# A change to a kernel

A Trainium2 kernel in raw Bass. Each change is traced through the code before it is run; then its result is given, and at the end why.

## The inputs

From the reference program:

~~~python
kernel_name = 'mk_cond_resid_d4_seqx_r8_2f5918'
~~~

The reference program's inputs, by name, type and shape:

~~~text
x: float32 [32, 32, 256]
itok_Bx257_0_4111: int32 [32, 257]
itok_B_37_3939: int32 [32]
itok_B_1_198: int32 [32]
itok_B_0_7: int32 [32]
fside_8xS_0: float32 [8, 32]
L0_cond_Wq: float32 [256, 256]
L0_cond_Wk: float32 [128, 256]
L0_cond_Wv: float32 [128, 256]
L0_cond_Wo: float32 [256, 256]
L0_cond_q_norm_scale: float32 [32]
L0_cond_k_norm_scale: float32 [32]
L0_cond_k_blocks: float32 [4112, 4, 16, 32]
L0_cond_v_blocks: float32 [4112, 4, 16, 32]
L1_cond_weights: float32 [200, 32, 32]
L2_cond_weights: float32 [8, 32, 32]
L3_cond_Wg: float32 [256, 1024]
L3_cond_Wu: float32 [256, 1024]
L3_cond_Wd: float32 [1024, 256]
L3_cond_Ag: float32 [8, 256, 16]
L3_cond_Bg: float32 [8, 16, 1024]
L3_cond_Au: float32 [8, 256, 16]
L3_cond_Bu: float32 [8, 16, 1024]
L3_cond_Ad: float32 [8, 1024, 16]
L3_cond_Bd: float32 [8, 16, 256]
~~~

## The kernel

This version passes the check below. Parts that the changes do not touch are left out, as marked.

~~~python
from contextlib import ExitStack
import concourse.bass as bass
import numpy as np
from concourse import mybir
F32 = mybir.dt.float32
F16 = mybir.dt.float16
F32R = mybir.dt.float32r
I32 = mybir.dt.int32
ALU = mybir.AluOpType
ACT = mybir.ActivationFunctionType
AX = mybir.AxisListType
P = 128
B, T, D = 32, 32, 256
H, G, HD = 8, 4, 32
GS = H // G
HALF = HD // 2
BLOCK, WINDOW = 16, 128
NBLK = 257
CACHE_BLOCKS = 16 * NBLK
GB = P // T
NG = B // GB
NPAIR = NG // 2
KD = D // P
SPAN = WINDOW + T
OLD = 9
SLOTS = 11
WIDTH = SLOTS * BLOCK
BT = 8
NT = B // BT
# ... lines 30 to 33 left out
NW = B * WS
# ... lines 35 to 41 left out
NF = FF // P
NR = 128
# ... lines 44 to 52 left out
def layout(fields):
    at, where = 0, {}
# ... lines 55 to 64 left out
def tables():
# ... lines 66 to 80 left out
    half = np.arange(HALF, dtype=np.float32) / np.float32(HALF)
# ... lines 82 to 97 left out
    put(c, C32, "group", s == (g % NG) * GB + g // NG)
    j, o = np.arange(WIDTH)[None, :] // BLOCK, np.arange(WIDTH)[None, :] % BLOCK
    put(c, C32, "own", (np.minimum(j, OLD - 1) * BT + s % BT) * BLOCK + o + TILE_AT[s // BT % 2])
# ... lines 101 to 107 stand in the diff
     ("wo", 0), "gate4", ("mix", 0), "up4", "gate5", "up5", ("kt", 1),
# ... lines 109 to 130 stand in the diff
VK_BANKS = (1, 2, 3, 4)
# ... lines 132 to 139 stand in the diff
    ctx = ExitStack()
    with ctx:
        def sb(name, shape, dt=F32):
            return ctx.enter_context(nc.sbuf_tensor(name, shape, dt))
# ... lines 144 to 154 left out
        table_rows = nc.dram_tensor("table_rows", (2 * TILE_ROWS + NEW_ROWS, KV), F32, kind="Internal").ap()
        mix_rows = nc.dram_tensor("mix_rows", (2, B, T * T), F32, kind="Internal").ap()
        k128 = sb("k128", [P, C128_N])
# ... lines 158 to 164 stand in the diff
            return k96[:, C96[name][0]:C96[name][1]]
        def c3(name):
            return k32[:, C32[name][0]:C32[name][1]]
        ident = c1("ident")
        (gu_raw,), (gu_low,) = share([("gu_raw", [P, 2 * KD, FF], F32)], [("gu_low", [P, 2 * KD, FF], F32R)])
# ... lines 170 to 179 left out
        (mix_raw,), (first_t,), (d_high,) = share(
            [("mix_raw", [B, 2, T * T], F32)], [("first_t", [P, NG, P], F32)], [("d_high", [P, NF * D], F32R)])
        (wq_raw, wk_raw, wv_raw, w_vkq), (b_high,) = share(
            [("wq_raw", [P, 2, D], F32), ("wk_raw", [P, D], F32), ("wv_raw", [P, D], F32),
             ("w_vkq", [P, KD, 512], F32)],
            [("b_high", [NR, 2 * FF], F32R)])
        (wo_raw,), (ad_high,) = share([("wo_raw", [P, 2, GS, G * HD], F32)], [("ad_high", [P, NF * NR], F32R)])
        a_high = sb("a_high", [P, 2 * KD * NR], F32R)
        bd_high = sb("bd_high", [NR, D], F32R)
        w_o = sb("w_o", [P, GS, D])
# ... lines 190 to 222 left out
        adapt = sb("adapt", [NR, B])
# ... lines 224 to 252 left out
        alive = sb("alive", [NW, BLOCK], F16)
        blk_diag = sb("blk_diag", [B, SLOTS, B])
        later_same = sb("later_same", [NW, NW], F16)
        same = sb("same", [NW, SLOTS, NT, BT], F16)
        moved_by = sb("moved_by", [B, WIDTH])
        rows = sb("rows", [B, WIDTH])
# ... lines 259 to 263 left out
        bias = sb("bias", [P, NG])
        R = range(2)
# ... lines 266 to 270 left out
        mask = (sb("mask0", [P, GB, SPAN]), mask1)
        prob = (sb("prob0", [P, GB, 2, SPAN]), prob1)
        p_near = (sb("p_near0", [P, 2 * P]), p_near1)
        prob_near = (sb("prob_near0", [P, 2, GB, T]), prob_near1)
        o_t = (sb("o_t0", [P, GS, GB, T]), o_t1)
        def twin(n):
            return int(n == 1)
        top = [sb(f"top{r}", [P, GB * 2]) for r in R]
        ntop = [sb(f"ntop{r}", [P, GB * 2]) for r in R]
        den = [sb(f"den{r}", [P, GB * 2]) for r in R]
        rden = [sb(f"rden{r}", [P, GB * 2]) for r in R]
# ... lines 282 to 304 left out
        psum = ctx.enter_context(nc.psum_tensor("bank", [P, 8, 512], F32))
        bank = [psum[:, n, :] for n in range(8)]
# ... lines 307 to 316 left out
        wq_in = sem("wq_in")
        wo_in = sem("wo_in")
# ... lines 319 to 330 left out
        k_out = [sem(f"k_out{t}") for t in range(NT)]
        v_out = [sem(f"v_out{t}") for t in range(NT)]
# ... lines 333 to 335 left out
        w_psum = sem("w_psum")
        w_ready = sem("w_ready")
        arg_ready = sem("arg_ready")
        sin_ready = sem("sin_ready")
# ... lines 340 to 343 left out
        k_used = sem("k_used")
# ... lines 345 to 358 left out
        alive_ready = sem("alive_ready")
        bdiag_ready = sem("bdiag_ready")
        brow_psum = sem("brow_psum")
        same_ready = sem("same_ready")
        rows_psum = sem("rows_psum")
# ... lines 364 to 366 left out
        mix_in = sem("mix_in")
        mix_eye = sem("mix_eye")
# ... lines 369 to 377 left out
        firstt_ready = sem("firstt_ready")
        mixer_psum = sem("mixer_psum")
        mixer_ready = sem("mixer_ready")
# ... lines 381 to 384 left out
        top_ready = sem("top_ready")
        ntop_ready = sem("ntop_ready")
        exp_ready = sem("exp_ready")
        rden_ready = sem("rden_ready")
        prob_ready = sem("prob_ready")
# ... lines 390 to 397 left out
        x1_ready = sem("x1_ready")
        mix_psum = sem("mix_psum")
        x3_ready = sem("x3_ready")
# ... lines 401 to 422 left out
        def over(ap, axis, n):
            ap = ap.unsqueeze(axis)
            shape = list(ap.shape)
            shape[axis] = n
            return ap.broadcast_to(shape)
# ... lines 428 to 433 left out
        def small(name, rows=P):
            at = SMALL[name]
# ... lines 436 to 443 left out
        def _(sp):
            sp.dma_start(len_i[:, 0:1], lens.rearrange("(b o) -> b o", o=1)).then_inc(lens_in, 16)
            sp.dma_start(k96[:, :], c96).then_inc(k96_in, 16)
            sp.dma_start(k128[:, 0:C128["hide"][0]], c128[:, 0:C128["hide"][0]]).then_inc(k128_in, 16)
            sp.dma_start(wk_raw[:, :], Wk).then_inc(wvk_in, 16)
            sp.dma_start(wv_raw[:, :], Wv).then_inc(wvk_in, 16)
# ... lines 450 to 460 stand in the diff
                    for g in range(G):
                        lo = int(TILE_AT[t % 2])
                        sp.dma_start(table_rows[lo:lo + TILE_ROWS, at + g * HD:at + (g + 1) * HD].rearrange(
                            "(p o) d -> p o d", o=BLOCK),
                            raw[:, g * BLOCK * HD:(g + 1) * BLOCK * HD].rearrange("p (o d) -> p o d", d=HD)
                        ).then_inc(out_sem[t], 16)
            def new_rows(half):
                sp.wait_ge(v_ready, 2 * half + 2)
                sp.wait_ge(k_ready, half + 1)
# ... lines 470 to 472 left out
            def mix_blocks():
                sp.wait_ge(mix_out, 32)
                for n, block in enumerate((first_bd, second_bd)):
                    for s in range(GB):
                        sp.dma_start(block[s * T:(s + 1) * T, :, s * T:(s + 1) * T],
                                     mix_rows[n, :, :].rearrange("(g s) (c d) -> s c g d", s=GB, d=T)[s]
                                     ).then_inc(mix_back, 16)
            def gate_up(name, src, a, c):
                sp.dma_start(gu_raw[:, a * KD:(a + 1) * KD, c], src.rearrange("(k p) f -> p k f", p=P)[:, :, c]
                             ).then_inc(w_in[name], 16)
# ... lines 483 to 488 stand in the diff
            for a, src in enumerate((Ag, Au)):
                for k in range(KD):
                    at = (a * KD + k) * NR
                    sp.dma_start(a_raw[:, at:at + NR].rearrange("p (n r) -> p n r", r=RANK),
                                 src[:, k * P:(k + 1) * P, :].rearrange("n p r -> p n r")).then_inc(w_in["a"], 16)
            gate_up("g0", Wg, 0, lower)
            sp.wait_ge(zero_set, 2)
            mix_blocks()
            for a, src in enumerate((Bg, Bu)):
# ... lines 498 to 504 stand in the diff
            for half in range(2):
                sp.dma_start(d_raw[:, half * half_d:(half + 1) * half_d].rearrange("p (k d) -> p k d", k=NF // 2),
                             Wd[half * FF // 2:(half + 1) * FF // 2, :].rearrange("(k p) f -> p k f", p=P)
                             ).then_inc(w_in[f"d{half}"], 16)
            sp.wait_ge(ssum_ready, SUMS)
# ... lines 510 to 512 left out
            sp.dma_start(bd_raw[:, :], Bd.rearrange("n r f -> (n r) f")).then_inc(w_in["bd"], 16)
            for t in range(2, NT):
                for r in R:
                    sp.wait_ge(kv_in[r], 16 * (GB + 1) * 2)
                scatter_rows(t)
            def store(m):
                for r in R:
                    sp.wait_ge(y_ready, 2 * m + r + 1)
# ... lines 521 to 525 left out
            sp.wait_ge(y_out, 16 * NG)
        LOADS = {name: {"a": 2 * KD, "ad": NF}.get(name, 1) for name in SPLITS}
        @block.gpsimd
        def _(pool):
            pool.memset(ones[:, :], 1.0).then_inc(ones_set, 1)
            pool.memset(first_bd[:, :, :], 0.0).then_inc(zero_set, 1)
            pool.memset(second_bd[:, :, :], 0.0).then_inc(zero_set, 1)
            def load_blocks(t):
                for dst, src, seen, done in ((k_raw, kb, k_out, k_in), (v_raw, vb, v_out, v_in)):
                    if t:
                        pool.wait_ge(seen[t - 1], 16 * G)
                    pool.indirect_dma_start(dst, None, src.rearrange("n g o d -> n (g o d)"),
                                            bass.IndirectOffsetOnAxis(ap=blk_i[0:BK, t:t + 1], axis=0)).then_inc(done, 16)
            pool.wait_ge(blk_ready, 1)
            load_blocks(0)
            pool.wait_ge(cond_in, 16)
            pool.wait_ge(subj_in, 16)
            for n, (w, i) in enumerate(((w1, cond_i), (w2, subj_i))):
                pool.indirect_dma_start(mix_raw[:, n, :], None, w.rearrange("n c d -> n (c d)"),
# ... lines 545 to 551 stand in the diff
                pool.wait_ge(k_out[t], 16 * G)
                pool.wait_ge(v_out[t], 16 * G)
                pool.wait_ge(new_out, 32)
# ... lines 555 to 564 left out
            def normalise(n, r):
                for half in range(2):
                    pool.wait_ge(rden_ready, 2 * n + half + 1)
                    s = slice(2 * half, 2 * half + 2)
                    v = prob[twin(n)][:, s, :, 0:P].rearrange("p s c i -> p (s c) i")
                    scale = rden[r][:, 4 * half:4 * half + 4]
                    pool.tensor_tensor(v, v, over(scale, 2, P), ALU.mult).then_inc(prob_ready, 1)
                    pool.tensor_tensor(prob_near[twin(n)][:, :, s, :].rearrange("p c s i -> p s c i"),
                                       prob[twin(n)][:, s, :, P:SPAN],
                                       over(scale.rearrange("p (s c) -> p s c", c=2), 3, T),
# ... lines 575 to 580 stand in the diff
                        load_blocks(step[1])
                    elif step[0] == "gather":
                        if m + 2 < NPAIR:
# ... lines 584 to 590 stand in the diff
        @block.scalar
        def _(act):
            act.dma_start(tab_i[:, :], table).then_inc(tab_in, 16)
# ... lines 594 to 597 left out
            act.dma_start(subj_i[:, :], subj.rearrange("(b o) -> b o", o=1)).then_inc(subj_in, 16)
            act.dma_start(cond_i[:, :], cond.rearrange("(b o) -> b o", o=1)).then_inc(cond_in, 16)
            def take_xt(half, k):
                act.wait_ge(xt_psum, 2 * half + k + 1)
# ... lines 602 to 608 stand in the diff
                for k in range(KD):
                    take_xt(half, k)
            act.wait_ge(arg_ready, 1)
            act.activation(trig[:, :, :, :].rearrange("p a g f -> p (a g f)"),
                           rest[:, :, :, :].rearrange("p a g f -> p (a g f)"), ACT.Sin).then_inc(sin_ready, 1)
            def take_vk(i):
# ... lines 615 to 619 left out
                act.copy(new_kv[:, 2 * i:2 * i + 2, KH:KV], src[:, :, 0:KH]).then_inc(v_ready, 1)
            def square_q(i):
                act.wait_ge(q_psum, i + 1)
                act.wait_ge(ssum_ready, i + 1)
                act.activation(sq[i % 2][:, :], bank[Q_BANKS[i]][:, :], ACT.Square).then_inc(sq_ready, 1)
            def root(at, lo, hi):
                act.wait_ge(meansq_ready, at)
                act.activation(rms[:, lo:hi], meansq[:, lo:hi], ACT.Sqrt).then_inc(rms_ready, 1)
            def take_qt(i):
                act.wait_ge(qt_psum, i + 1)
                src = bank[QT_BANKS[i]][:, :].rearrange("p (n s c) -> p (n s) c", n=2, s=GB)
                for c in range(2):
# ... lines 632 to 640 stand in the diff
                                bank[6][:, :].rearrange("p (k g h d) -> p k g h d", k=KD, g=G, h=GS)[:, :, :, h, :])
            last.then_inc(w_ready, 1)
# ... lines 643 to 657 stand in the diff
                    if n == 1:
# ... lines 659 to 666 stand in the diff
                            last = act.activation(v, v, ACT.Exp, bias=ntop[r][:, j:j + 1], scale=qscale[:, n, j:j + 1],
                                                  accum_out=den[r][:, j:j + 1])
                        last.then_inc(exp_ready, 1)
                elif stage == "pt0":
                    act.wait_ge(pfar_psum, 2 * n + 1)
                    act.copy(p_far[r][:, 0:2, :].rearrange("p s c -> p (s c)"), b[2][:, :]).then_inc(pfar0_ready, 1)
                elif stage == "pv":
                    act.wait_ge(o_psum, n + 1)
                    act.copy(o_t[twin(n)][:, :, :, :].rearrange("p h s t -> p s h t"), heads(b)).then_inc(o_ready, 1)
                elif stage == "mix":
                    act.wait_ge(mix_psum, n + 1)
                    act.wait_ge(bias_ready, 1)
                    act.activation(xs[:, n, :], b[2][:, 0:D], ACT.Identity, bias=bias[:, n:n + 1]).then_inc(x3_ready, 1)
# ... lines 680 to 683 left out
            def take_high(name):
                act.wait_ge(w_in[name], 16 * LOADS[name])
                act.copy(WEIGHTS[name][1], WEIGHTS[name][0]).then_inc(high_ready, 1)
            def h_high_part(m, f):
                act.wait_ge(hf_ready, NF * m + f + 1)
                act.copy(h_high[:, f, :], hf[f % 2][:, :]).then_inc(hhigh_ready, 1)
            def ffn(piece, m):
                if piece == "adapt":
                    act.wait_ge(lowraw_ready, m + 1)
                    act.copy(low_high[:, :], low_raw[:, :]).then_inc(lowhigh_ready, 1)
                if piece.startswith("up"):
                    f = int(piece[2:])
                    act.wait_ge(gu_psum, NF * m + f + 1)
                    act.activation(th[f % 3][:, :], FFN_BANKS[f % 3][:, 0:PAIR_TOK], ACT.Tanh,
                                   scale=0.5).then_inc(tanh_ready, 1)
# ... lines 699 to 701 left out
                    h_high_part(m, NF - 1)
                elif piece == "down_lora1":
# ... lines 704 to 710 stand in the diff
                    elif step[0] in ("split", "high"):
                        take_high(step[1])
                    elif step[0] == "prod":
                        act.wait_ge(mixer_psum, step[1] + 1)
                        act.copy(mixer[:, 4 * step[1]:4 * step[1] + 4, :].rearrange("p g c -> p (g c)"),
                                 bank[MIX_BANKS[step[1]][1]][:, :]).then_inc(mixer_ready, 1)
# ... lines 717 to 723 stand in the diff
            for piece in FFN_PIECES:
                ffn(piece, NPAIR - 1)
        @block.vector
        def _(dve):
# ... lines 728 to 741 left out
            dve.tensor_scalar(diag_len[:, :], c3("eye32"), len_f[:, 0:1], None, ALU.mult).then_inc(pos_ready, 1)
# ... lines 743 to 754 left out
            dve.tensor_copy(blk_i[:, :], small("slots", BP)).then_inc(blk_ready, 1)
            then(dve.tensor_copy(wblk_f[:, :], small("writer", NW)[:, 0:1]))
# ... lines 757 to 763 left out
            dve.scalar_tensor_tensor(later_same[:, :], wblk_rows, wblk_f[:, 0:1], c9("later"), ALU.is_equal, ALU.mult
                                     ).then_inc(later_ready, 1)
            dve.wait_ge(k128_in, 16)
            dve.tensor_scalar(thresh[:, :], small("lens"), -BIG, BIG * WINDOW, ALU.mult, ALU.add)
            then(dve.scalar_tensor_tensor(angle[:, :, :], over(small("pos"), 2, HALF), c1("tok"),
                                          over(c1("freq"), 1, NG), ALU.add, ALU.mult))
# ... lines 770 to 779 left out
            dve.tensor_scalar(r2[:, 1, :], r2[:, 1, :], -float(np.pi / 2), None, ALU.add).then_inc(arg_ready, 1)
# ... lines 781 to 783 left out
            dve.scalar_tensor_tensor(alive[:, :], later_writes, 0.0, written[:, :], ALU.is_equal, ALU.mult
                                     ).then_inc(alive_ready, 1)
# ... lines 786 to 791 left out
            dve.tensor_scalar(diag_subj[:, :], c3("eye32"), subj_f[:, 0:1], None, ALU.mult).then_inc(scale_ready, 1)
            dve.wait_ge(brow_psum, 1)
            dve.tensor_scalar(same[:, :, :, :].rearrange("w j t b -> w (j t b)"), blk_rows, wblk_f[:, 0:1], None,
                              ALU.is_equal).then_inc(same_ready, 1)
            def rope_table(n):
                for a, (dst, t) in enumerate(((rope_c, 1), (rope_s, 0))):
                    scale = small("scale")[:, a * 2 * HD:(a + 1) * 2 * HD].rearrange("p (n d) -> p n d", n=2)[:, n, :]
                    last = dve.tensor_tensor(dst[:, n, :, :].rearrange("p g (a f) -> p g a f", a=2),
                                             over(trig[:, t, :, :], 2, 2),
                                             over(scale.rearrange("p (a f) -> p a f", a=2), 1, NG), ALU.mult)
                then(last)
            dve.wait_ge(scale_psum, 1)
            dve.wait_ge(sin_ready, 1)
            dve.tensor_scalar(adapt[:, :], small("subj"), c1("adapter"), None, ALU.is_equal)
# ... lines 806 to 814 left out
            def k_products(i):
                dve.wait_ge(v_ready, i + 1)
                n = slice(2 * i % KHALF, 2 * i % KHALF + 2)
                products(by_head(k_sin[i // 2][:, n, :], G), by_head(k_cos[i // 2][:, n, :], G),
                         by_head(bank[VK_BANKS[i]][:, :].rearrange("p (t c) -> p t c", t=2)[:, :, KH:KV], G), 0,
                         slice(2 * i, 2 * i + 2), G).then_inc(k_used, 1)
# ... lines 821 to 828 left out
            def k_finish(j):
                lo, hi = 16 * j, 16 * (j + 1)
                sum_squares(j, 2 * j + 2, lo)
                mean_squares(j + 1, lo, hi)
                dve.wait_ge(k_used, 2 * j + 2)
                k3 = k_sin[j][:, :, :].rearrange("p t c -> p (t c)")
                then(dve.tensor_tensor(k3, k3, k_cos[j][:, :, :].rearrange("p t c -> p (t c)"), ALU.add))
                dve.wait_ge(rms_ready, j + 1)
                then(dve.reciprocal(rstd[:, lo:hi], rms[:, lo:hi]))
# ... lines 838 to 852 stand in the diff
            then(dve.scalar_tensor_tensor(moved_by[:, :], won, 0.0, moved_by[:, :], ALU.is_gt, ALU.mult))
            then(dve.tensor_tensor(rows[:, :], moved_by[:, :], own, ALU.add))
            width = WIDTH
            for k in (3, 2, 1, 0):
                width -= 1 << k
                last = dve.copy_predicated(rows[:, 0:width], over(bits[:, k], 1, width), rows[:, 1 << k:width + (1 << k)])
# ... lines 859 to 866 stand in the diff
                dve.wait_ge(q_psum, NPAIR)
                groups = slice(2 * i, 2 * i + 2)
                products(by_head(q_sin[:, groups, :], H), by_head(q_cos[:, groups, :], H),
                         by_head(bank[Q_BANKS[i]][:, :].rearrange("p (t c) -> p t c", t=2), H), 1, groups, H
# ... lines 871 to 902 left out
            def attention(stage, n, r, b, pair):
                first = isinstance(pair, int) and pair == 0
# ... lines 905 to 911 left out
                elif stage == "scores":
                    dve.wait_ge(mask_ready, n + 1)
                    for half in range(2):
                        dve.wait_ge(scores_psum, 2 * n + half + 1)
                        dve.nop(nofuse=True)
                        for j in range(4 * half, 4 * half + 4):
                            s = (j // 2) % 2
                            last = dve.tensor_tensor_reduce(
                                prob[twin(n)][:, j // 2, j % 2, :], b[(2, 0)[half] + j % 2][:, s * SPAN:(s + 1) * SPAN],
                                mask[twin(n)][:, j // 2, :], 1.0, -3.0e38, ALU.add, ALU.max, top[r][:, j:j + 1])
                        last.then_inc(top_ready, 1)
                        dve.wait_ge(top_ready, 2 * n + half + 1)
# ... lines 924 to 929 stand in the diff
                        q = slice(4 * half, 4 * half + 4)
                        dve.reciprocal(rden[r][:, q], den[r][:, q]).then_inc(rden_ready, 1)
                elif stage == "pt1":
# ... lines 933 to 936 left out
                    dve.tensor_copy(p_near[twin(n)][:, :], b[0][:, 0:2 * P]).then_inc(pnear_ready, 1)
                elif stage == "wo":
                    dve.wait_ge(wo_psum, n + 1)
                    dve.tensor_tensor(xs[:, n, :], b[0][:, 0:D], xs[:, n, :], ALU.add).then_inc(x1_ready, 1)
# ... lines 941 to 948 left out
            def h_whole(m, f):
                b = FFN_BANKS[f % 3]
                at = NF * m + f + 1
                dve.wait_ge(tanh_ready, at)
                dve.scalar_tensor_tensor(gs[f % 2][:, :], th[f % 3][:, :], 1.0, b[:, 0:PAIR_TOK], ALU.add,
                                         ALU.mult).then_inc(gs_ready, 1)
                dve.wait_ge(gs_ready, at)
                dve.scalar_tensor_tensor(hf[f % 2][:, :], b[:, PAIR_TOK:], 0.5, gs[f % 2][:, :], ALU.mult,
                                         ALU.mult).then_inc(hf_ready, 1)
            def ffn(piece, m):
# ... lines 959 to 985 left out
                elif piece == "tail2":
                    for r in R:
                        dve.wait_ge(down_psum, 2 * m + r + 1)
                        dve.wait_ge(x3_ready, 2 * m + r + 1)
# ... lines 990 to 996 stand in the diff
                    elif step[0] == "mask":
                        if 2 * m + 2 + step[1] < NG:
                            make_mask(2 * m + 2 + step[1])
                    elif step[0] == "first":
                        dve.wait_ge(firstt_psum, step[1] + 1)
                        dve.tensor_copy(first_t[:, 4 * step[1]:4 * step[1] + 4, :].rearrange("p g c -> p (g c)"),
                                        bank[MIX_BANKS[step[1]][0]][:, :]).then_inc(firstt_ready, 1)
                    elif step[0] in ("split", "low"):
                        take_low(step[1])
                    elif step[0] in STAGES:
                        stage, r = step
                        attention(stage, 2 * m + 2 + r, r, HIGH_BANKS if first_pair and r else LOW_BANKS, pair)
            def take_low(name):
# ... lines 1010 to 1016 stand in the diff
            for piece in FFN_PIECES:
                ffn(piece, NPAIR - 1)
        @block.tensor
        def _(pe):
# ... lines 1021 to 1027 left out
            pe.matmul(small("slots", BP), own_blk[:, :, :].rearrange("s j b -> s (j b)"), c3("tile"), start=True, stop=True)
# ... lines 1029 to 1039 left out
            last.then_inc(w_psum, 1)
# ... lines 1041 to 1056 left out
            def project_vk(i):
                pe.wait_ge(xt_ready, 2 + 2 * (i // 2))
                project(i, VK_BANKS[i], slice(0, KV), vk_psum)
            def project_q(i):
                if i >= 2:
                    pe.wait_ge(k_used, i - 1)
                project(i, Q_BANKS[i], slice(KV, 512), q_psum)
            def turn_q(i):
                if i == 0:
                    pe.wait_ge(k_used, 4)
                pe.wait_ge(q_used, i + 1)
                for n in range(2):
                    for h in range(GS):
                        dst = bank[QT_BANKS[i]][:, n * GS * P:(n + 1) * GS * P].rearrange(
                            "p (s h t) -> p h s t", s=GB, h=GS)[:, h, :, :]
                        for k, part in enumerate((q_cos, q_sin)):
                            last = pe.matmul(dst, part[:, 2 * i + n, h * KH:(h + 1) * KH], ident, start=(k == 0),
                                             stop=(k == 1))
                last.then_inc(qt_psum, 1)
            pe.wait_ge(w_ready, 1)
            project_vk(0)
            pe.wait_ge(scale_ready, 1)
# ... lines 1079 to 1094 stand in the diff
                at = SMALL["rows"][1] + j * BLOCK
# ... lines 1096 to 1109 stand in the diff
            pe.transpose(bank[0][:, at:at + B], rows[:, 0:P], ident[0:B, 0:B])
            for s in range(GB):
# ... lines 1112 to 1117 stand in the diff
            for s in range(GB):
                last = pe.matmul(bank[0][s * T:(s + 1) * T, at:at + NG], side_b[:, :], c3("group")[:, s * NG:(s + 1) * NG],
# ... lines 1120 to 1125 left out
            at = SMALL["qscale"][1:]
            for q in range(2 * GS):
                e, h = q // GS, q % GS
                last = pe.matmul(bank[0][q * T:(q + 1) * T, at[0]:at[1]], c1("eye"),
                                 q_spread[:, h, e, :, :, :].rearrange("p n s c -> p (n s c)"), start=True, stop=True,
# ... lines 1131 to 1149 stand in the diff
                last.then_inc(mixer_psum, 1)
            def attention(stage, n, r, b, pair):
                first = isinstance(pair, int) and pair == 0
                if stage == "kt":
                    pe.wait_ge(kv_in[r], (pair + 1) * (GB + 1) * 16)
                    if first and r == 0:
# ... lines 1156 to 1160 left out
                    elif first:
                        pe.wait_ge(qt_ready, 3)
# ... lines 1163 to 1170 stand in the diff
                        pe.transpose(b[0][:, s * P:(s + 1) * P], far[r][:, s, 0:G * HD], ident)
                    pe.transpose(b[1][:, 0:P], near[r][:, 0:G * HD], ident).then_inc(kt_psum, 1)
                elif stage == "scores":
                    pe.wait_ge(far_kt_ready, n + 1)
                    pe.wait_ge(near_kt_ready, n + 1)
                    if first and r == 0:
                        pe.wait_ge(qt_ready, 1)
                    elif first:
                        pe.wait_ge(qt_ready, NPAIR)
# ... lines 1180 to 1187 stand in the diff
                        for s in range(2):
                            for c in range(2):
                                q = slice(64 * c, 64 * c + 64)
                                last = pe.matmul(b[(2, 0)[half] + c][:, s * SPAN:(s + 1) * SPAN],
                                                 q_bd[q, n, 2 * half + s, :, :, :].rearrange("p c h t -> p (c h t)"),
                                                 k_t[twin(n)][q, 2 * half + s, :], start=True, stop=True)
                        last.then_inc(scores_psum, 1)
# ... lines 1195 to 1200 stand in the diff
                    last.then_inc(pfar_psum, 1)
                    if half:
                        pe.wait_ge(prob_ready, 4 * n + 4)
                        for c in range(2):
                            last = pe.transpose(b[0][:, c * P:(c + 1) * P],
                                                prob_near[twin(n)][:, c, :, :].rearrange("p s i -> p (s i)"), ident)
                        last.then_inc(pnear_psum, 1)
                elif stage == "pv":
                    pe.wait_ge(pfar0_ready, n + 1)
                    pe.wait_ge(pfar1_ready, n + 1)
                    if first and r == 0:
                        pe.wait_ge(mixer_ready, 1)
# ... lines 1213 to 1234 left out
                elif stage == "mix":
                    pe.wait_ge(x1_ready, n + 1)
                    pe.wait_ge(mixer_ready, n // 4 + 1)
                    pe.matmul(b[2][:, 0:D], mixer[:, n, :], xs[:, n, :],
                              start=True, stop=True).then_inc(mix_psum, 1)
                elif stage == "xt":
                    pe.wait_ge(x3_ready, n + 1)
                    if not first and r == 0:
                        pe.wait_ge(top_ready, 2 * n + 4)
# ... lines 1244 to 1254 left out
            def ffn(piece, m):
# ... lines 1256 to 1265 left out
                elif piece.startswith("gate") or piece.startswith("up"):
                    a = int(piece.startswith("up"))
                    f = int(piece[-1])
                    if piece == "gate0":
# ... lines 1270 to 1274 left out
                        if isinstance(m, int) and m == 0:
                            pe.wait_ge(split_ready, SPLITS.index("b0") + 1)
# ... lines 1277 to 1307 left out
                        down(r, k)
            def down(r, k):
# ... lines 1310 to 1316 stand in the diff
                    elif step[0] == "use":
                        pe.wait_ge(split_ready, SPLITS.index(step[1]) + 1)
                    elif step[0] == "first":
                        turn_first(step[1])
                    elif step[0] == "prod":
                        compose(step[1])
# ... lines 1323 to 1329 stand in the diff
            for piece in FFN_PIECES:
                ffn(piece, NPAIR - 1)
NAMES = [("x", "x"), ("itok_Bx257_0_4111", "table"), ("itok_B_37_3939", "lens"), ("itok_B_1_198", "cond"),
         ("itok_B_0_7", "subj"), ("fside_8xS_0", "side"), ("L0_cond_Wq", "Wq"), ("L0_cond_Wk", "Wk"),
         ("L0_cond_Wv", "Wv"), ("L0_cond_Wo", "Wo"), ("L0_cond_q_norm_scale", "qs"), ("L0_cond_k_norm_scale", "ks"),
# ... lines 1335 to 1354 left out
~~~

## The check

Each version is built for the chip and then run in the instruction-level simulator with its race detector on. The run must end, and the outputs must be finite and agree with the reference within bounds. A version can fail by a data race, a semaphore race, a deadlock, NaN or inf, wrong values, a read of memory that it has not written, or a refusal by the build. The simulator fills memory that was never written with NaN and refuses most reads of bytes that still belong to an earlier tile.

## Change 1, to the kernel above

~~~diff
--- before.py
+++ after.py
@@ -101,7 +101,7 @@
     return a, b, c
 FFN_PIECES = (["lora", "adapt"] + [f"{k}{f}" for f in range(NF) for k in ("gate", "up")]
               + ["down00", "down01", "down10", "down11", "down_lora0", "down_lora1", "tail0", "tail1", "tail2"])
-STAGES = ["kt", "scores", "den", "pt0", "pt1", "pv", "wo", "mix", "xt", "xf"]
+STAGES = ["kt", "exp0", "exp1", "norm0", "norm1", "scores", "den", "pt0", "pt1", "pv", "wo", "mix", "xt", "xf"]
 LOOP_ORDER = (
     [("kt", 0), "lora", "adapt", ("scores", 0), ("mask", 1), "gate0", ("den", 0), "up0", "gate1", "up1",
      ("pt0", 0), "gate2", ("pt1", 0), "up2", "gate3", ("pv", 0), ("gather", 0), "up3",
@@ -109,22 +109,27 @@
      "gate6", "up6", ("scores", 1), ("mask", 2), "gate7", ("den", 1), "up7", ("xt", 0), ("xf", 0), "down00", "down01", ("pt0", 1),
      "down10", ("pt1", 1), "down11", "down_lora0", ("pv", 1), ("gather", 1),
      "down_lora1", ("wo", 1), "tail0", ("mix", 1), "tail1", ("xt", 1), "tail2", ("xf", 1)])
-START_ORDER = (
-    [("mask", 0), ("kt", 0), ("scores", 0), ("mask", 1), ("kt", 1), ("den", 0), ("high", "a"), ("high", "g0"),
-     ("scores", 1), ("first", 0), ("pt0", 0), ("prod", 0), ("pt1", 0), ("den", 1), ("gather", 0), ("gather", 1), ("load", 2),
-     ("low", "a"), ("low", "g0"), ("pv", 0), ("pt0", 1), ("wo", 0), ("high", "b0"), ("pt1", 1), ("mix", 0), ("pv", 1),
-     ("xt", 0), ("xf", 0), ("low", "b0"), ("wo", 1), ("high", "u0"), ("low", "u0"), ("mix", 1), ("xt", 1), ("xf", 1),
-     ("high", "b1")])
+START_PE = [("kt", 0), ("scores", 0), ("first", 0), ("kt", 1), ("pt0", 0), ("scores", 1), ("pt1", 0), ("prod", 0),
+            ("pv", 0), ("wo", 0), ("mix", 0), ("pt0", 1), ("xt", 0), ("pt1", 1), ("pv", 1), ("wo", 1), ("mix", 1), ("xt", 1)]
+START_ACT = [("kt", 0), ("exp0", 0), ("exp1", 0), ("pt0", 0), ("high", "a"), ("prod", 0), ("exp0", 1), ("pv", 0), ("exp1", 1),
+             ("pt0", 1), ("mix", 0), ("high", "g0"), ("xf", 0), ("high", "b0"), ("pv", 1), ("high", "u0"), ("mix", 1),
+             ("xf", 1), ("high", "b1")]
+START_DVE = [("mask", 0), ("kt", 0), ("scores", 0), ("mask", 1), ("first", 0), ("norm0", 0), ("kt", 1), ("norm1", 0),
+             ("scores", 1), ("pt1", 0), ("low", "a"), ("wo", 0), ("norm0", 1), ("mask", 2), ("norm1", 1), ("pt1", 1),
+             ("low", "g0"), ("xf", 0), ("wo", 1), ("low", "b0"), ("xf", 1), ("low", "u0")]
+START_POOL = [("gather", 0), ("gather", 1), ("load", 2)]
 FIRST_ORDER = (
-    [("use", "a"), "lora", "adapt", ("low", "b1"), ("mask", 0), ("use", "g0"), "gate0", ("first", 1), ("use", "u0"), ("use", "b1"),
-     "up0",
-     ("kt", 0), ("prod", 1), ("scores", 0), ("mask", 1), "gate1", "up1", ("den", 0), "gate2",
-     "up2", ("pt0", 0), ("pt1", 0), ("split", "g1"), "gate3", ("pv", 0), ("split", "u1"), "up3", ("wo", 0), ("use", "g1"), "gate4", ("mix", 0),
+    [("use", "a"), "lora", "adapt", ("use", "g0"), "gate0", ("low", "b1"), ("use", "u0"), ("use", "b1"), ("kt", 0), "up0",
+     ("scores", 0), ("mask", 1), "gate1", ("first", 1), "up1", ("den", 0), ("prod", 1), "gate2", "up2",
+     ("pt0", 0), ("pt1", 0), ("split", "g1"), "gate3", ("pv", 0), ("split", "u1"), "up3", ("wo", 0), ("use", "g1"), "gate4",
+     ("mix", 0),
      ("gather", 0), ("load", 3), ("use", "u1"), "up4", ("split", "d0"), "gate5", "up5", ("kt", 1), ("split", "d1"),
      "gate6", "up6", ("scores", 1), ("mask", 2), "gate7", ("den", 1), ("split", "ad"), "up7", ("xt", 0), ("xf", 0),
      ("use", "d0"), ("use", "d1"), "down00", "down01", ("split", "bd"), ("pt0", 1), "down10", ("pt1", 1), "down11",
      ("use", "ad"), "down_lora0", ("pv", 1), ("gather", 1), "down_lora1", ("wo", 1), "tail0", ("mix", 1), "tail1",
      ("xt", 1), ("use", "bd"), "tail2", ("xf", 1)])
+def pair_is_first(order):
+    return order in (START_PE, START_ACT, START_DVE)
 SPLITS = ("a", "g0", "b0", "u0", "b1", "g1", "u1", "d0", "d1", "ad", "bd")
 SUMS = 6
 KHALF = NG // 2
@@ -132,8 +137,8 @@
 Q_BANKS = (5, 6, 1, 2)
 QT_BANKS = (3, 4, 5, 6)
 MIX_BANKS = ((1, 1), (0, 2))
-SMALL = {"slots": (0, 0, NT), "writer": (0, 4, 8), "later": (0, 8, 24), "pos": (7, 0, NG), "lens": (7, 32, 64), "subj": (0, 64, 96),
-         "scale": (0, 96, 224), "rows": (0, 224, 224 + WIDTH), "place": (0, 400, 400 + B + NG), "bias": (0, 440, 448),
+SMALL = {"slots": (0, 0, NT), "writer": (0, 4, 8), "later": (0, 8, 24), "pos": (7, 0, NG), "lens": (7, 32, 64), "subj": (6, 64, 96),
+         "scale": (6, 96, 224), "rows": (0, 224, 224 + WIDTH), "place": (0, 400, 400 + B + NG), "bias": (0, 440, 448),
          "qscale": (0, 448, 512)}
 def build(nc, x, table, lens, cond, subj, side, Wq, Wk, Wv, Wo, qs, ks, kb, vb, w1, w2,
           Wg, Wu, Wd, Ag, Bg, Au, Bu, Ad, Bd, c128, c96, c32, out):
@@ -158,7 +163,7 @@
         k96 = sb("k96", [NW, C96_N])
         k32 = sb("k32", [B, C32_N])
         ones = sb("ones", [P, P])
-        primer = sb("primer", [P, 1])
+        primer = sb("primer", [P, 3])
         def c1(name):
             return k128[:, C128[name][0]:C128[name][1]]
         def c9(name):
@@ -450,11 +455,6 @@
             sp.dma_start(xs[:, 4:8, :], x[16:32, :, :].rearrange("(g s) t d -> (s t) g d", s=GB)).then_inc(x_in[1], 16)
             sp.dma_start(wq_raw[:, :, :], Wq.rearrange("(a p) d -> p a d", p=P)).then_inc(wq_in, 16)
             sp.dma_start(k128[:, C128["hide"][0]:], c128[:, C128["hide"][0]:]).then_inc(masks_in, 16)
-            for a in range(2):
-                for h in range(GS):
-                    sp.dma_start(wo_raw[:, a, h, :].rearrange("p (g d) -> p g d", g=G),
-                                 Wo[a * P:(a + 1) * P, :].rearrange("p (g h d) -> p g h d", g=G, h=GS)[:, :, h, :]
-                                 ).then_inc(wo_in, 16)
             def scatter_rows(t):
                 for raw, come, out_sem, at in ((k_raw, k_in, k_out, 0), (v_raw, v_in, v_out, KH)):
                     sp.wait_ge(come, 16 * (t + 1))
@@ -483,6 +483,11 @@
             scatter_rows(0)
             new_rows(0)
             new_rows(1)
+            for a in range(2):
+                for h in range(GS):
+                    sp.dma_start(wo_raw[:, a, h, :].rearrange("p (g d) -> p g d", g=G),
+                                 Wo[a * P:(a + 1) * P, :].rearrange("p (g h d) -> p g h d", g=G, h=GS)[:, :, h, :]
+                                 ).then_inc(wo_in, 16)
             sp.wait_ge(mix_eye, 1)
             for n in range(2):
                 sp.dma_start(mix_rows[n, :, :], mix_raw[:, n, :]).then_inc(mix_out, 16)
@@ -498,7 +503,7 @@
                 sp.dma_start(b_raw[:, a * FF:(a + 1) * FF], src.rearrange("n r f -> (n r) f")).then_inc(w_in[f"b{a}"], 16)
                 if a == 0:
                     gate_up("u0", Wu, 1, lower)
-                    scatter_rows(1)
+            scatter_rows(1)
             gate_up("g1", Wg, 0, upper)
             gate_up("u1", Wu, 1, upper)
             sp.wait_ge(mixer_psum, 2)
@@ -545,7 +550,6 @@
                                         bass.IndirectOffsetOnAxis(ap=i[:, :], axis=0)).then_inc(mix_in, 16)
             pool.indirect_dma_start(side_b[:, :], None, side,
                                     bass.IndirectOffsetOnAxis(ap=subj_i[:, :], axis=0)).then_inc(side_in, 16)
-            load_blocks(1)
             def prepare(n, r):
                 t = n // 2
                 pool.wait_ge(place_ready, 1)
@@ -575,6 +579,7 @@
                                        ALU.mult).then_inc(prob_ready, 1)
             for r in R:
                 prepare(r, r)
+            load_blocks(1)
             def pair_steps(order, m):
                 for step in order:
                     if step[0] == "load":
@@ -584,7 +589,7 @@
                             prepare(2 * m + 4 + step[1], step[1])
                     elif step[0] == "den":
                         normalise(2 * m + 2 + step[1], step[1])
-            pair_steps(START_ORDER, -1)
+            pair_steps(START_POOL, -1)
             pair_steps(FIRST_ORDER, 0)
             for m in range(1, NPAIR - 1):
                 pair_steps(LOOP_ORDER, m)
@@ -602,7 +607,7 @@
                 act.copy(x_t[:, k, 4 * half:4 * half + 4, :].rearrange("p g t -> p (g t)"),
                          bank[1 + 2 * half + k][:, :]).then_inc(xt_ready, 1)
             act.wait_ge(ones_set, 1)
-            act.activation(primer[:, :], ones[:, 0:1], ACT.Sin)
+            act.activation(primer[:, 0:1], ones[:, 0:1], ACT.Sin)
             act.wait_ge(w_psum, 1)
             act.copy(w_vkq[:, :, 0:KV], bank[5][:, :].rearrange("p (k c) -> p k c", k=KD)).then_inc(w_ready, 1)
             for half in range(2):
@@ -632,9 +637,11 @@
                     last = act.mul(q_bd[:, 2 * i:2 * i + 2, :, c, :, :].rearrange("p n s h t -> p (n s) (h t)"), src,
                                    c1("pair")[:, c:c + 1])
                 last.then_inc(qt_ready, 1)
+            act.activation(primer[:, 1:2], ones[:, 0:1], ACT.Sqrt)
             for i in range(4):
                 take_vk(i)
-            root(1, 0, KHALF * G)
+                if i == 2:
+                    root(1, 0, KHALF * G)
             act.wait_ge(w_psum, 2)
             for h in range(GS):
                 last = act.copy(w_vkq[:, :, KV + h * KH:KV + (h + 1) * KH].rearrange("p k (g d) -> p k g d", g=G),
@@ -643,15 +650,15 @@
             root(2, KHALF * G, NG * G)
             for i in range(4):
                 square_q(i)
-            act.wait_ge(w_psum, 3)
-            act.copy(w_o[:, :, :].rearrange("p h d -> p (h d)"), bank[7][:, :]).then_inc(w_ready, 1)
             act.wait_ge(bias_psum, 1)
             act.copy(bias[:, :], small("bias")).then_inc(bias_ready, 1)
             take_qt(0)
             root(3, NG * G, NG * (G + H))
-            act.activation(primer[:, :], ones[:, 0:1], ACT.Exp)
+            act.activation(primer[:, 2:3], ones[:, 0:1], ACT.Exp)
             for i in range(1, NPAIR):
                 take_qt(i)
+            act.wait_ge(w_psum, 3)
+            act.copy(w_o[:, :, :].rearrange("p h d -> p (h d)"), bank[7][:, :]).then_inc(w_ready, 1)
             def attention(stage, n, r, b, pair):
                 first = isinstance(pair, int) and pair == 0
                 if stage == "kt":
@@ -659,8 +666,8 @@
                         return
                     act.wait_ge(kt_psum, n + 1)
                     act.copy(k_t[twin(n)][:, :, 0:P], b[0][:, :].rearrange("p (s i) -> p s i", s=GB)).then_inc(far_kt_ready, 1)
-                elif stage == "scores":
-                    for half in range(2):
+                elif stage in ("scores", "exp0", "exp1"):
+                    for half in range(2) if stage == "scores" else (int(stage[3]),):
                         act.wait_ge(ntop_ready, 2 * n + half + 1)
                         for j in range(4 * half, 4 * half + 4):
                             v = prob[twin(n)][:, j // 2, j % 2, :]
@@ -704,7 +711,7 @@
                     act.wait_ge(lowdraw_ready, m + 1)
                     act.copy(lowd_high[:, :], lowd_raw[:, :]).then_inc(lowdhigh_ready, 1)
             def steps(order, m, pair):
-                first_pair = order is START_ORDER
+                first_pair = pair_is_first(order)
                 for step in order:
                     if isinstance(step, str):
                         ffn(step, m)
@@ -717,7 +724,7 @@
                     elif step[0] in STAGES:
                         stage, r = step
                         attention(stage, 2 * m + 2 + r, r, HIGH_BANKS if first_pair and r else LOW_BANKS, pair)
-            steps(START_ORDER, -1, 0)
+            steps(START_ACT, -1, 0)
             steps(FIRST_ORDER, 0, 1)
             for m in range(1, NPAIR - 1):
                 steps(LOOP_ORDER, m, m + 1)
@@ -838,15 +845,6 @@
                 dve.tensor_tensor(by_head(new_kv[:, 4 * j:4 * j + 4, 0:KH], G), by_head(k_sin[j][:, :, :], G),
                                   over(rstd[:, lo:hi].rearrange("p (t h) -> p t h", h=G), 3, HD), ALU.mult
                                   ).then_inc(k_ready, 1)
-            k_products(0)
-            rope_table(1)
-            k_products(1)
-            k_finish(0)
-            k_products(2)
-            k_products(3)
-            k_finish(1)
-            dve.wait_ge(mix_in, 32)
-            dve.tensor_scalar(mix_raw[:, :, ::T + 1], mix_raw[:, :, ::T + 1], 1.0, None, ALU.add).then_inc(mix_eye, 1)
             dve.wait_ge(rows_psum, 1)
             won, own = small("rows", B), c3("own")
             then(dve.scalar_tensor_tensor(moved_by[:, :], won, float(TILE_ROWS - 1), own, ALU.add, ALU.subtract))
@@ -859,8 +857,17 @@
                 if k:
                     then(last)
             last.then_inc(shift_ready, 1)
+            k_products(0)
+            rope_table(1)
+            k_products(1)
+            k_finish(0)
+            k_products(2)
+            k_products(3)
+            k_finish(1)
             dve.wait_ge(place_psum, 1)
             dve.tensor_copy(place_i[:, :], small("place")).then_inc(place_ready, 1)
+            dve.wait_ge(mix_in, 32)
+            dve.tensor_scalar(mix_raw[:, :, ::T + 1], mix_raw[:, :, ::T + 1], 1.0, None, ALU.add).then_inc(mix_eye, 1)
             def q_sums(i):
                 sum_squares(i, 4 + i + 1, NG * G + 16 * i)
             def q_rotate(i):
@@ -924,6 +931,19 @@
                         q = slice(4 * half, 4 * half + 4)
                         dve.scalar_tensor_tensor(ntop[r][:, q], top[r][:, q], -1.0, qscale[:, n, q], ALU.mult, ALU.mult
                                                  ).then_inc(ntop_ready, 1)
+                elif stage in ("norm0", "norm1"):
+                    half = int(stage[4])
+                    dve.wait_ge(exp_ready, 2 * n + half + 1)
+                    q = slice(4 * half, 4 * half + 4)
+                    dve.reciprocal(rden[r][:, q], den[r][:, q]).then_inc(rden_ready, 1)
+                    dve.wait_ge(rden_ready, 2 * n + half + 1)
+                    s = slice(2 * half, 2 * half + 2)
+                    v = prob[twin(n)][:, s, :, 0:P].rearrange("p s c i -> p (s c) i")
+                    dve.tensor_tensor(v, v, over(rden[r][:, q], 2, P), ALU.mult).then_inc(prob_ready, 1)
+                    dve.tensor_tensor(prob_near[twin(n)][:, :, s, :].rearrange("p c s i -> p s c i"),
+                                      prob[twin(n)][:, s, :, P:SPAN],
+                                      over(rden[r][:, q].rearrange("p (s c) -> p s c", c=2), 3, T),
+                                      ALU.mult).then_inc(prob_ready, 1)
                 elif stage == "den":
                     for half in range(2):
                         dve.wait_ge(exp_ready, 2 * n + half + 1)
@@ -990,7 +1010,7 @@
                         dve.tensor_tensor(row(xs, 2 * m + r), FFN_BANKS[3 - r][:, 0:D], row(xs, 2 * m + r), ALU.add
                                           ).then_inc(y_ready, 1)
             def steps(order, m, pair):
-                first_pair = order is START_ORDER
+                first_pair = pair_is_first(order)
                 for step in order:
                     if isinstance(step, str):
                         ffn(step, m)
@@ -1010,7 +1030,7 @@
                 dve.wait_ge(high_ready, SPLITS.index(name) + 1)
                 raw, high, low = WEIGHTS[name]
                 dve.tensor_tensor(low, raw, high.bitcast(F32), ALU.subtract).then_inc(split_ready, 1)
-            steps(START_ORDER, -1, 0)
+            steps(START_DVE, -1, 0)
             steps(FIRST_ORDER, 0, 1)
             for m in range(1, NPAIR - 1):
                 steps(LOOP_ORDER, m, m + 1)
@@ -1079,16 +1099,6 @@
             pe.matmul(small("scale"), ones[0:1, :], scale_row[:, :, :, :].rearrange("p a n d -> p (a n d)"),
                       start=True, stop=True)
             pe.matmul(small("subj"), ones[0:B, :], diag_subj[:, :], start=True, stop=True).then_inc(scale_psum, 1)
-            project_vk(1)
-            project_vk(2)
-            project_vk(3)
-            pe.wait_ge(wq_in, 16)
-            for k in range(KD):
-                for j in range(2):
-                    last = pe.transpose(bank[6][:, (2 * k + j) * P:(2 * k + j + 1) * P],
-                                        wq_raw[:, j, k * P:(k + 1) * P], ident)
-            last.then_inc(w_psum, 1)
-            pe.wait_ge(w_ready, 2)
             pe.wait_ge(alive_ready, 1)
             pe.wait_ge(same_ready, 1)
             for j in range(SLOTS):
@@ -1096,14 +1106,15 @@
                 last = pe.matmul(bank[0][0:B, at:at + BLOCK], same[:, j, :, :].rearrange("w t b -> w (t b)"), alive[:, :],
                                  start=True, stop=True)
             last.then_inc(rows_psum, 1)
-            project_q(0)
-            project_q(1)
-            project_q(2)
-            project_q(3)
-            pe.wait_ge(wo_in, 64)
-            for h in range(GS):
-                for a in range(2):
-                    last = pe.transpose(bank[7][:, h * D + a * P:h * D + (a + 1) * P], wo_raw[:, a, h, :], ident)
+            project_vk(1)
+            project_vk(2)
+            project_vk(3)
+            pe.wait_ge(wq_in, 16)
+            pe.wait_ge(k_used, 2)
+            for k in range(KD):
+                for j in range(2):
+                    last = pe.transpose(bank[6][:, (2 * k + j) * P:(2 * k + j + 1) * P],
+                                        wq_raw[:, j, k * P:(k + 1) * P], ident)
             last.then_inc(w_psum, 1)
             pe.wait_ge(shift_ready, 1)
             at = SMALL["place"][1]
@@ -1112,6 +1123,11 @@
                 last = pe.matmul(bank[0][s * T:(s + 1) * T, at + B:at + B + NG], rows[:, P:SPAN],
                                  c3("group")[:, s * NG:(s + 1) * NG], start=True, stop=True, tile_position=(0, s * T))
             last.then_inc(place_psum, 1)
+            pe.wait_ge(w_ready, 2)
+            project_q(0)
+            project_q(1)
+            project_q(2)
+            project_q(3)
             turn_q(0)
             pe.wait_ge(side_in, 16)
             at = SMALL["bias"][1]
@@ -1131,19 +1147,22 @@
                                  tile_position=(0, q * T))
             last.then_inc(qscale_psum, 1)
             turn_q(3)
+            pe.wait_ge(wo_in, 64)
+            for h in range(GS):
+                for a in range(2):
+                    last = pe.transpose(bank[7][:, h * D + a * P:h * D + (a + 1) * P], wo_raw[:, a, h, :], ident)
+            last.then_inc(w_psum, 1)
             def turn_first(half):
                 if half == 0:
                     pe.wait_ge(mix_back, 2 * GB * 16)
                     pe.wait_ge(top_ready, 2)
                 else:
-                    pe.wait_ge(x1_ready, 1)
+                    pe.wait_ge(top_ready, 6)
                 for g in range(4):
                     last = pe.transpose(bank[MIX_BANKS[half][0]][:, g * P:(g + 1) * P], first_bd[:, 4 * half + g, :], ident)
                 last.then_inc(firstt_psum, 1)
             def compose(half):
                 pe.wait_ge(firstt_ready, half + 1)
-                if half:
-                    pe.wait_ge(x3_ready, 1)
                 for g in range(4):
                     last = pe.matmul(bank[MIX_BANKS[half][1]][:, g * P:(g + 1) * P], first_t[:, 4 * half + g, :],
                                      second_bd[:, 4 * half + g, :], start=True, stop=True)
@@ -1163,8 +1182,6 @@
                     else:
                         pe.wait_ge(x1_ready, n)
                         pe.wait_ge(o_ready, n)
-                        if n == 2:
-                            pe.wait_ge(firstt_ready, 2)
                         if r == 0:
                             pe.wait_ge(xf_ready, n - 1)
                     for s in range(GB):
@@ -1180,8 +1197,6 @@
                         pe.wait_ge(w_ready, 3)
                     else:
                         pe.wait_ge(x3_ready, n)
-                        if n == 2:
-                            pe.wait_ge(mixer_ready, 2)
                         if r == 0:
                             pe.wait_ge(xf_ready, n)
                     for half in range(2):
@@ -1195,6 +1210,8 @@
                 elif stage in ("pt0", "pt1"):
                     half = int(stage[2])
                     pe.wait_ge(prob_ready, 4 * n + 2 * half + 1)
+                    if isinstance(n, int) and n == 2:
+                        pe.wait_ge(mixer_ready, 2)
                     for j in range(4):
                         last = pe.transpose(b[2 + half][:, j * P:(j + 1) * P],
                                             prob[twin(n)][:, 2 * half + j // 2, j % 2, 0:P], ident)
@@ -1310,7 +1327,7 @@
                 product(FFN_BANKS[3 - r][:, 0:D], [x[:, k, r * P:(r + 1) * P] for x in m_h],
                         [w[:, k, :] for w in w_d], k == 0, False)
             def steps(order, m, pair):
-                first_pair = order is START_ORDER
+                first_pair = pair_is_first(order)
                 for step in order:
                     if isinstance(step, str):
                         ffn(step, m)
@@ -1323,7 +1340,7 @@
                     elif step[0] in STAGES:
                         stage, r = step
                         attention(stage, 2 * m + 2 + r, r, HIGH_BANKS if first_pair and r else LOW_BANKS, pair)
-            steps(START_ORDER, -1, 0)
+            steps(START_PE, -1, 0)
             steps(FIRST_ORDER, 0, 1)
             for m in range(1, NPAIR - 1):
                 steps(LOOP_ORDER, m, m + 1)
~~~

### Trace

1. Hunks in order.
- `STAGES` gains exp0/exp1/norm0/norm1. `START_ORDER` becomes START_PE, START_ACT, START_DVE, START_POOL. FIRST_ORDER moves `first 1`, `prod 1`, `low b1`, `kt 0` and drops `mask 0`.
- `pair_is_first` is added. `SMALL` moves subj and scale from bank 0 to bank 6. `primer` becomes 3 columns.
- SP: the Wo loads go after `new_rows(1)`, and `scatter_rows(1)` goes after the Bu load.
- Pool: `load_blocks(1)` follows both prepares; the start has no normalise.
- ACT: Sqrt primer; root(1) after take_vk(2); the w_o copy comes last; exp stages.
- DVE: the rows block precedes k_products; mix_eye follows place_i; norm stages.
- PE: rows matmuls earlier; a `k_used` 2 wait; place before project_q; Wo transposes after turn_q(3); waits changed in turn_first, compose, kt, scores and pt.

2. Does the Q-weight transpose overwrite scale or subj in bank 6? It fills columns 0..511, while those sit at 64..224. Readers are `adapt` and the rope_table calls. Printed DVE order is k_products(0), rope_table(1), k_products(1), whose increment makes k_used 2. PE has `pe.wait_ge(k_used, 2)` before the transposes, so the visible reads are over. ACT reads bank 6 after w_psum 2, and project_q(1) refills it only after `pe.wait_ge(w_ready, 2)`.

3. Do PE's early rows matmuls in bank 0 meet a DVE read? They wait for alive_ready and same_ready, whose producers come after the earlier small reads. DVE then reads scale and subj in bank 6, another bank. `won` is read only after rows_psum. The place transposes follow shift_ready, the last instruction of the rows block.

4. Does bias (bank 0, 440..448) collide with the place_i read at 400..440? PE runs project_q, then turn_q(0), which waits for q_used 1. DVE issues the place copy before any Q products, so that wait puts the copy behind. The waits between bias and qscale are in left-out lines; the bias copy on ACT only moved ahead of the w_o copy.

5. Setup cycle hunt. PE: rows, vk1..3, k_used 2, Q transposes, shift_ready, place, w_ready 2. k_used 2 needs v_ready 2 (take_vk(1)) and DVE past rows, fed by rows_psum issued earlier. k_finish(0) needs rms_ready 1. ACT's root(1) follows take_vk(2), and PE issues project_vk(2) before it reaches w_psum 2. k_finish(1) needs root(2), behind ACT's w_psum 2 wait. PE reaches w_psum 2 with k_used 2 alone. shift_ready comes before all k work. No cycle.

6. ACT's tail: bias_psum, take_qt(0), root(3), take_qt(1..3), then w_psum 3. PE makes them in that order, with Wo after turn_q(3). `wo_in` 64 needs SP through new_rows(1), which needs v_ready 4 and k_ready 2, both produced before. Bank 7 pos and lens were read by DVE at the start. PE's printed `pe.wait_ge(w_ready, 3)` is in scores, and START_PE puts ("scores",1) ahead of ("wo",0), so w_o is ready.

7. SP and Pool. Prepare(0) and prepare(1) wait for place_ready, k_out[0], v_out[0] and new_out; SP supplies these before the Wo loads. Then load_blocks(1) waits for k_out[0] 64 and feeds scatter_rows(1), which feeds prepare(2) with t=1. START_POOL at m=-1 gives prepare(2), prepare(3), load 2. SP before scatter_rows(1) needs mix_eye, whose DVE inputs do not depend on load 1. All tables are ordered.

8. Start orders. PE first 0 needs top_ready 2 (DVE scores 0) and mix_back. DVE first 0 then gives firstt_ready 1. norm0 0 needs exp_ready 1, from ACT exp0, already ahead. kt 1 on PE precedes DVE kt 1. PE scores 1 needs that kt; DVE scores 1 comes after norm1 0. PE pt1 0 needs prob_ready 3, then 4, both made by norm1 0. PE prod 0 frees ACT prod 0; exp0 1 needs ntop_ready 3 from scores 1. ACT pv 0 feeds PE wo 0, DVE wo 0 feeds mix 0.

9. Could PE xt 0 be stuck? It needs x3_ready 1 from ACT mix 0, which stands after exp1 1 and pt0 1. ACT pt0 1 needs pfar_psum 3, from PE ("pt0",1), placed before ("xt",0). That needs prob_ready 5 from norm0 1, after DVE wo 0. PE pt1 1 needs 7 and 8, from norm1 1. DVE xf 0 follows low g0, whose high g0 is after ACT mix 0. wo 1, mix 1 and xt 1 follow alike.

10. Counters. Per n, rden_ready rises by 2 and prob_ready by 4: after n=0,1 they hold 4 and 8. Pool's first normalise at n=2 waits for rden_ready 5, so its increments come after DVE's. pfar_psum order on PE is 1,2,3,4. In norm, the product waits for its own reciprocal; far columns are scaled in place and near columns only read, so the two tensor_tensor calls touch disjoint bytes. Both have SBUF inputs starting at partition 0.

11. Masks: START makes 0,1,2. Mask 2 rewrites mask[0] after DVE scores 0. FIRST makes 3 and 4, LOOP at m=1 makes 5 and 6. Splits: ACT high a,g0,b0,u0,b1; DVE low a,g0,b0,u0, then b1 in FIRST. Both match SPLITS, and `use b1` on PE follows gate0, which DVE can pass before low b1.

12. Mixer half 1 uses banks 0 and 2. Scores n=2 read b[0] in half 1 and b[2] in half 0; `pe.wait_ge(top_ready, 6)` is exactly 2·2+2. LOW_BANKS is left out; b[0], b[2] as banks 0, 2 fits these waits. DVE's firstt read ends before compose (firstt_ready 2), hence before pt1's write to b[0]. Compose's bank is read by ACT; pt0 n=2 waits `mixer_ready, 2`. The removed kt and scores waits now stand before first 1 on PE, so they guard nothing there. first_t shares space with d_high, but prod 1 precedes split d0, and SP waits for mixer_psum 2.

13. `order in (START_PE, ...)` compares lists; FIRST and LOOP differ from all three, so HIGH_BANKS stays with the start only. The primer columns are separate, and all read `ones` after ones_set.

14. Weighing: no fault found. The riskiest new access is the transpose over scale in bank 6, closed by `pe.wait_ge(k_used, 2)`. The remaining doubt lies in left-out lines: the shared buffers of the n=1 twins and the waits around qscale. The forecast is a pass.

Verdict before the run: it passes the check (chance of passing: 80 in 100).

### Result

The version passed the check. It also gave the right result on a Trainium2 chip.

## Why change 1 passed

A near version failed with a data race:

~~~text
PsumBankConflict: PSUM bank conflict (core 0): DVE READ(bank) and the earlier PE WRITE(bank) both use PSUM bank 0, partitions 0-31, and nothing orders them: the earlier instruction is PE instruction #45 and engine DVE is only synchronized with PE instructions through #34.
Prior Instruction I-1649 :  PE Matmult out=[dt.float32@bank_set+384:[[4096, 32], [1, 16]]] in=[dt.float16@alive_set:[[16, 96], [1, 16]], dt.float16@same_set+320:[[352, 96], [1, 32]]] start_tensor_calc=True stop_tensor_calc=True tile_size=(128, 32) tile_position=(0, 0)  update:S[rows_psum]++1
[cut]
~~~

From that version to this one:

~~~diff
--- before.py
+++ after.py
@@ -138,6 +138,6 @@
 QT_BANKS = (3, 4, 5, 6)
 MIX_BANKS = ((1, 1), (0, 2))
-SMALL = {"slots": (0, 0, NT), "writer": (0, 4, 8), "later": (0, 8, 24), "pos": (7, 0, NG), "lens": (7, 32, 64), "subj": (0, 64, 96),
-         "scale": (0, 96, 224), "rows": (0, 224, 224 + WIDTH), "place": (0, 400, 400 + B + NG), "bias": (0, 440, 448),
+SMALL = {"slots": (0, 0, NT), "writer": (0, 4, 8), "later": (0, 8, 24), "pos": (7, 0, NG), "lens": (7, 32, 64), "subj": (6, 64, 96),
+         "scale": (6, 96, 224), "rows": (0, 224, 224 + WIDTH), "place": (0, 400, 400 + B + NG), "bias": (0, 440, 448),
          "qscale": (0, 448, 512)}
 def build(nc, x, table, lens, cond, subj, side, Wq, Wk, Wv, Wo, qs, ks, kb, vb, w1, w2,
@@ -1111,4 +1111,5 @@
             project_vk(3)
             pe.wait_ge(wq_in, 16)
+            pe.wait_ge(k_used, 2)
             for k in range(KD):
                 for j in range(2):
~~~

The weak point is the move of the `rows` matmuls ahead of `project_vk(1)`. PE now issues them after `alive_ready` and `same_ready`, and neither wait covers DVE's reads of scale and subj after `scale_psum`.

In the near version scale and subj lay in bank 0. The message names the last rows matmul: `bank_set+384` is 224 + 10·16 and `same_set+320` is 10·32, so j = 10, PE #45. DVE was synchronized only through #34, likely the subj matmul that signals `scale_psum`. The reader is likely the `adapt` read or a table read in left-out lines; `rope_table(1)` follows the DVE wait on `rows_psum`.

Before the change, PE waited for `w_ready` 2 first. ACT made that after `root(1, ...)`, which needs `k_finish(0)`, later than these DVE reads.

Here `"subj": (6, 64, 96)` and `"scale": (6, 96, 224)` put the reads in another bank. That exposes them to the Wq transposes into bank 6. `pe.wait_ge(k_used, 2)` closes this: DVE runs `k_products(0)`, `rope_table(1)`, `k_products(1)`, so the second increment follows the last printed read of scale. The move without that wait was not run.

The rule that unordered accesses by two engines to one bank and quadrant conflict comes from the message and the Trainium skill's PSUM page.

The trace in hindsight. The forecast was right. Step 2, with step 3's "in bank 6, another bank", decided it; together they name both changes that separate this version from the near one: the new bank and the new wait. Step 3 did not say that the rows matmuls would otherwise meet those reads in bank 0.
Step 5 is false in "PE reaches w_psum 2 with k_used 2 alone": `pe.wait_ge(wq_in, 16)` also stands there, and `project_vk(2)` and `project_vk(3)` wait for `xt_ready` 4. None of these closes a cycle.
Step 6 is false in "PE makes them in that order": PE issues `turn_q(0)` before the bias matmuls, while ACT waits for `bias_psum` before `take_qt(0)`. This is harmless, because the only printed wait on PE between the two is `pe.wait_ge(side_in, 16)`, which Pool's load feeds.
Step 7 is false in that SP supplies all four semaphores: `place_ready` comes from DVE's copy into `place_i`.
Step 12 took LOW_BANKS from a guess, and step 4 rested partly on left-out waits before qscale. The pass shows no conflict or deadlock in either place in the simulator; the chip run gave the right result.

To carry over. When matmuls into a PSUM bank are issued earlier, list every other engine's read of that bank and find the wait that orders it. If the operands are moved to another bank instead, check that bank's next writer in the same way.
